# A change to a kernel

A Trainium2 kernel in Tile for eight cores. Each change is traced through the code before it is run; then its result is given, and at the end why.

## The inputs

From the reference program:

~~~python
kernel_name = 'mk_perceiver_d1_seqx_r2_171e0f'
~~~

The reference program's inputs, by name, type and shape, before any split over the cores:

~~~text
x: bfloat16 [16, 64, 512]
ctx_1024: bfloat16 [16, 1601, 512]
L0_xattn_Wq: bfloat16 [512, 512]
L0_xattn_Wk: bfloat16 [512, 512]
L0_xattn_Wv: bfloat16 [512, 512]
L0_xattn_Wp: bfloat16 [512, 512]
L0_xattn_bp: bfloat16 [512]
L0_attn_Wq: bfloat16 [512, 512]
L0_attn_bq: bfloat16 [512]
L0_attn_Wk: bfloat16 [512, 512]
L0_attn_bk: bfloat16 [512]
L0_attn_Wv: bfloat16 [512, 512]
L0_attn_bv: bfloat16 [512]
L0_attn_Wo: bfloat16 [512, 512]
L0_attn_bo: bfloat16 [512]
L0_ffn_W_fc: bfloat16 [2048, 512]
L0_ffn_W_proj: bfloat16 [512, 2048]
~~~

## The kernel

This version passes the check below.

~~~python
from fractions import Fraction
import ml_dtypes
import numpy as np
import concourse.bass as bass
from concourse import mybir
from concourse.kernels.custom_comms.operand import DstId, remote_transfer
from concourse.libnrt import CoreAddress, get_dma_mask_from_physical, logical_to_physical_core_id
from concourse.masks import make_identity
B3 = ("core_a", "core_b", "hbm")
BF = mybir.dt.bfloat16
F32 = mybir.dt.float32
AF = mybir.ActivationFunctionType
OP = mybir.AluOpType
NH, HD, D, NQ, NK, NB = 16, 32, 512, 64, 1601, 2
FF = 2048
EPS = 1e-5
SC = HD ** -0.5
SUM_RANGE = 1e13
def input_shard_spec():
    return {"x": (B3, None, None), "ctx_1024": (B3, None, None)}
def lif_thresholds(beta=Fraction(9, 10), thr=Fraction(1), steps=5):
    pieces = [(None, None, Fraction(0), Fraction(0), 0)]
    for _ in range(steps):
        new = []
        for lo, hi, a, c, n in pieces:
            cuts = [lo]
            if a > 0:
                t = (thr - c) / a
                if (lo is None or t > lo) and (hi is None or t < hi):
                    cuts.append(t)
            cuts.append(hi)
            for l, h in zip(cuts, cuts[1:]):
                fired = (a > 0 and l is not None and a * l + c >= thr) or (a == 0 and c > thr)
                a2, c2 = beta * a + 1, beta * c - (thr if fired else 0)
                t = (thr - c2) / a2
                if (l is None or t > l) and (h is None or t < h):
                    new.append((l, t, a2, c2, n))
                    new.append((t, h, a2, c2, n + 1))
                else:
                    new.append((l, h, a2, c2, n + (l is not None and a2 * l + c2 >= thr)))
        pieces = new
    out = []
    for (_, h, _, _, n), (l, _, _, _, m) in zip(pieces, pieces[1:]):
        assert h == l and m >= n
        out += [float(h)] * (m - n)
    assert len(out) == steps and pieces[0][4] == 0
    return out
def tables():
    bf = ml_dtypes.bfloat16
    bias = -(2.0 ** np.linspace(-4.0, -0.3, NH))[:, None] * np.arange(NQ)[None, :]
    E = np.repeat(np.exp(bias).reshape(2, 2, 4, NQ).transpose(1, 3, 0, 2).reshape(128, 8)[:, :, None], HD, axis=2).astype(bf)
    ind = np.zeros((4, 128), bf)
    ali = np.zeros((4, 4, 2, NQ), bf)
    for half in range(2):
        a = np.stack([np.stack([bias[4 * (2 * gh + half) + r] for gh in range(2)]) for r in range(4)]) / SC
        hi = a.astype(bf)
        ali[half], ali[2 + half] = hi, (a - hi.astype(np.float64)).astype(bf)
        ind[half, half * 64:half * 64 + 64] = ind[2 + half, half * 64:half * 64 + 64] = 1
    sel = np.zeros((128, 2, NQ), bf)
    for r in range(4):
        for gh in range(2):
            sel[32 * r + gh, gh, :] = 1
    return {"E": E, "ind": ind, "ali": ali, "sel": sel}
def kernel(tc, ins, outs):
    nc = tc.nc
    PS = bass.MemoryType.PSUM
    x, ctx = ins["x"], ins["ctx_1024"]
    cf = ctx.rearrange("b s d -> (b s) d")
    xf = x.rearrange("b s d -> (b s) d")
    taus = lif_thresholds()
    consts = tables()
    with (
        tc.tile_pool(name="w", bufs=1) as wp,
        tc.tile_pool(name="work", bufs=1) as wk,
        tc.tile_pool(name="pt", bufs=3) as ptp,
        tc.tile_pool(name="pm", bufs=3, space=PS) as pm,
        tc.tile_pool(name="pa", bufs=1, space=PS) as pa,
    ):
        nc.scalar.preload_act_table_set("natural_log_exp_and_others")
        def wload(name, shape=(128, 4, 512)):
            return wp.tile(list(shape), BF, name=name)
        yT = wload("yT", (128, 4, NB * NK + 14))
        ytail = wload("ytail", (128, 4, 16))
        x_all = wload("x_all", (128, 512))
        x_row = wload("x_row", (128, 2, 512))
        Wk, Wv, Wq, Wp = (wload(n) for n in ("Wk", "Wv", "Wq", "Wp"))
        aq, ak, av, ao = (wload(n) for n in ("aqT", "akT", "avT", "aoT"))
        fc = wload("fcT", (128, 4, FF))
        pj = wload("pjT", (128, 16, 512))
        bor, bvE = wload("bor", (64, 512)), wload("bvE", (128, 8, HD))
        bq, bk = (wload(n, (128, 4)) for n in ("bq", "bk"))
        E, ind, ali, sel = (wload(n, c.shape) for n, c in consts.items())
        def natural(w):
            return w.rearrange("(k p) e -> p k e", p=128)
        def tr(out, in_):
            nc.sync.dma_start_transpose(out=out, in_=in_)
        def ytr(a, b):
            tr(yT[:, :, a:b], cf[a:b, :])
        wk_in = natural(ins["L0_xattn_Wk"])
        nc.scalar.dma_start(out=Wk[:, :, 0:256], in_=wk_in[:, :, 0:256])
        ytr(0, 256)
        nc.scalar.dma_start(out=Wk[:, :, 256:512], in_=wk_in[:, :, 256:512])
        ytr(256, 512)
        nc.scalar.dma_start(out=x_all[:], in_=xf)
        nc.scalar.dma_start(out=Wv[:], in_=natural(ins["L0_xattn_Wv"]))
        ytr(512, 1024)
        nc.scalar.dma_start(out=Wq[:], in_=natural(ins["L0_xattn_Wq"]))
        for a, b in ((1024, 1616), (1616, 2128), (2128, 2640), (2640, 3200)):
            ytr(a, b)
        tr(ytail[:], cf[3186:3202, :])
        nc.gpsimd.tensor_copy(yT[:, :, 3200:3202], ytail[:, :, 14:16])
        nc.sync.dma_start(out=Wp[:], in_=natural(ins["L0_xattn_Wp"]))
        nc.sync.dma_start(out=x_row[0:64], in_=x.rearrange("b s d -> s b d"))
        for b in range(2):
            nc.sync.dma_start(out=x_row[64:128, b, :], in_=ins["L0_xattn_bp"][:].partition_broadcast(64))
        nc.sync.dma_start(out=bor[:], in_=ins["L0_attn_bo"][:].partition_broadcast(64))
        for t, (n, c) in zip((E, ind, ali, sel), consts.items()):
            nc.sync.dma_start(out=t[:], in_=nc.inline_tensor(c, name="tbl_" + n)[:])
        with nc.allow_non_contiguous_dma(reason="small bias columns"):
            for t, n in ((bq, "bq"), (bk, "bk")):
                nc.sync.dma_start(out=t[:], in_=ins["L0_attn_" + n].rearrange("(k p) -> p k", p=128))
        for h in range(2):
            for a in range(2):
                c0 = (2 * a + h) * 128
                nc.sync.dma_start(out=bvE[h * 64:(h + 1) * 64, a * 4:(a + 1) * 4, :],
                                  in_=ins["L0_attn_bv"][c0:c0 + 128].partition_broadcast(64).rearrange("p (r d) -> p r d", r=4))
        nc.gpsimd.tensor_mul(bvE[:], bvE[:], E[:])
        for t, n in ((aq, "Wq"), (ak, "Wk"), (av, "Wv"), (ao, "Wo")):
            tr(t[:], ins["L0_attn_" + n][:, :])
        for i in range(4):
            tr(fc[:, :, i * 512:(i + 1) * 512], ins["L0_ffn_W_fc"][i * 512:(i + 1) * 512, :])
        for i in range(4):
            tr(pj[:, i * 4:(i + 1) * 4, :], ins["L0_ffn_W_proj"][:, i * 512:(i + 1) * 512])
        ident = wload("ident", (128, 128))
        make_identity(nc, ident[:])
        twice = wload("twice", (128, 64))
        for h in range(2):
            nc.gpsimd.tensor_copy(twice[h * 64:(h + 1) * 64, :], ident[h * 64:(h + 1) * 64, h * 64:(h + 1) * 64])
        ones = wload("ones", (128, 32))
        nc.gpsimd.memset(ones[:], 1.0)
        epsc = wp.tile([128, 1], F32, name="epsc")
        nc.gpsimd.memset(epsc[:], EPS)
        negm = wload("negm", (128, 4, 32))
        nc.gpsimd.memset(negm[:], 0.0)
        def mm(shape, dtype=F32, tag="mm"):
            return pm.tile(list(shape), dtype, tag=tag, name=tag)
        turn = [""]
        def wtile(shape, dtype, tag):
            tag = tag + turn[0]
            return wk.tile(list(shape), dtype, tag=tag, name=tag)
        def ln_apply_T(X, mv, n, tag, then=lambda: None):
            rs = wtile([n, 2], F32, "rs")
            nc.scalar.activation(rs[:, 0:1], mv[:, 1:2], AF.Ln, bias=epsc[:n, :])
            nc.scalar.activation(rs[:, 1:2], rs[:, 0:1], AF.Exp, scale=-0.5)
            xn = wtile([n, 512], BF, "xn" + tag)
            for c in range(2):
                nc.vector.tensor_scalar(xn[:, c * 256:(c + 1) * 256], X[c], mv[:, 0:1], rs[:, 1:2], OP.subtract, OP.mult)
            then()
            yield
            tp = mm([128, 4, n], BF)
            for k in range(4):
                nc.tensor.transpose(tp[:, k, :], xn[:, k * 128:(k + 1) * 128], ident[:n, :n])
            xT = wtile([128, 4, n], BF, "xT" + tag)
            nc.vector.tensor_copy(xT[:], tp[:])
            return xT
        def recip(out, in_, tag):
            l = wtile([128, 256], F32, tag)
            nc.scalar.activation(l[:], in_, AF.Ln)
            nc.scalar.activation(out, l[:], AF.Exp, scale=-1.0)
        KT = wload("KT", (128, 4, NK))
        V = wload("V", (128, 13, 512))
        QT = wload("QT", (128, 4, 128))
        res = wload("res", (128, 2, 256))
        def kproj(b, c):
            k0 = b * NK + c * 512
            k1 = min(k0 + 512, (b + 1) * NK)
            parts = [(k0, k1)] if b or c else [(0, 256), (256, 512)]
            for g2 in ((0, 1), (2, 3)):
                for a, e in parts:
                    for g in g2:
                        p = mm([128, 512])
                        for k in range(4):
                            nc.tensor.matmul(p[:, :e - a], lhsT=Wk[:, k, g * 128:(g + 1) * 128], rhs=yT[:, k, a:e], start=k == 0, stop=k == 3)
                        (nc.scalar.copy if g == 3 else nc.vector.tensor_copy)(KT[:, g, a - b * NK:e - b * NK], p[:, :e - a])
                        yield
        def vproj(b, t):
            k0 = b * NK + t * 128
            n = min(128, (b + 1) * NK - k0)
            p = mm([128, 512])
            for k in range(4):
                nc.tensor.matmul(p[:n, :], lhsT=yT[:, k, k0:k0 + n], rhs=Wv[:, k, :], start=k == 0, stop=k == 3)
            (nc.scalar.copy if t % 2 else nc.vector.tensor_copy)(V[:n, t, :], p[:n, :])
        def scores(b, ts):
            sc = pa.tile([128, 4, 512], F32, tag="sc", name="sc")
            for i, t in enumerate(ts):
                k0 = t * 128
                n = min(128, NK - k0)
                for g in range(4):
                    for r in range(4):
                        nc.tensor.matmul(sc[:n, r, i * 256 + g * 64:i * 256 + g * 64 + 64], lhsT=KT[r * 32:(r + 1) * 32, g, k0:k0 + n],
                                         rhs=QT[r * 32:(r + 1) * 32, g, b * 64:(b + 1) * 64], start=True, stop=True, tile_position=(r * 32, 0))
            n = min(128, NK - ts[0] * 128)
            pt = ptp.tile([128, 4, 512], BF, tag="pt", name="pt")
            w = 256 * len(ts)
            nc.scalar.activation(pt[:n, :, :w], sc[:n, :, :w], AF.Exp, scale=SC)
            if len(ts) == 1:
                return pt, pt
            ps = ptp.tile([128, 4, 256], BF, tag="ps", name="ps")
            nc.vector.tensor_add(ps[:], pt[:, :, 0:256], pt[:, :, 256:512])
            return pt, ps
        def pv(b, ts, pts, acc):
            pt, ps = pts
            for i, t in enumerate(ts):
                n = min(128, NK - t * 128)
                last = t == 12
                for g in range(4):
                    for r in range(4):
                        h = 4 * g + r
                        nc.tensor.matmul(acc[r * 32:(r + 1) * 32, g * 64:(g + 1) * 64], lhsT=V[:n, t, h * 32:(h + 1) * 32],
                                         rhs=pt[:n, r, i * 256 + g * 64:i * 256 + (g + 1) * 64], start=t == 0 and g == 0, stop=last,
                                         tile_position=(0, r * 32), skip_group_check=True)
            for r in range(4):
                nc.tensor.matmul(acc[r * 32:(r + 1) * 32, 256:512], lhsT=ones[:n, :], rhs=ps[:n, r, 0:256],
                                 start=False, stop=last, tile_position=(0, r * 32), skip_group_check=True)
        accs, fill, flag_value = {}, [], []
        bad = wp.tile([128, 1], BF, name="bad")
        nc.gpsimd.memset(bad[:], 0.0)
        flag = wp.tile([1, 1], mybir.dt.int32, name="flag")
        def xattn(b):
            pend = None
            for c in range(7):
                ts = [2 * c, 2 * c + 1] if c < 6 else [12]
                if b == 0 and c < 2:
                    yield from kproj(0, c)
                elif c % 2 == 0 and (b or c > 2):
                    yield from kproj(b, c // 2)
                if b == 0 and c == 0:
                    pro = prologue()
                    for t in range(4):
                        next(pro, None)
                        vproj(b, t)
                elif b or c > 1:
                    for t in ts:
                        vproj(b, t)
                        yield
                pt = scores(b, ts)
                if pend:
                    if b not in accs:
                        accs[b] = pa.tile([128, 512], F32, tag="acc", name="acc")
                    pv(b, *pend, accs[b])
                yield c == 6 or None
                pend = (ts, pt)
            pv(b, *pend, accs[b])
            yield
        def xattn_max(b):
            nm = wtile([64, 4, 32], BF, "nm")
            nc.vector.memset(nm[:], 0.0)
            part = wtile([64, 4], F32, "part")
            for g in range(4):
                for r in range(4):
                    for j in range(4):
                        w = min(512, NK - j * 512)
                        p = mm([64, 512])
                        nc.tensor.matmul(p[:, :w], lhsT=QT[r * 32:(r + 1) * 32, g, b * 64:(b + 1) * 64], rhs=KT[r * 32:(r + 1) * 32, g, j * 512:j * 512 + w],
                                         start=True, stop=True, tile_position=(r * 32, 0))
                        nc.vector.tensor_reduce(part[:, j:j + 1], p[:, :w], mybir.AxisListType.X, OP.max)
                    nc.vector.tensor_reduce(nm[:, r, g:g + 1], part[:], mybir.AxisListType.X, OP.max, negate=True)
            mp = mm([128, 64], BF)
            nc.tensor.transpose(mp[:], nm[:].rearrange("q r c -> q (r c)"), ident[:64, :64])
            mT = wtile([128, 64], BF, "nmT")
            nc.vector.tensor_copy(mT[:], mp[:])
            qb, mb = (wtile([128, 4, 4, 64], BF, n) for n in ("qb", "mb"))
            nc.vector.memset(qb[:], 0.0)
            for r in range(4):
                nc.vector.tensor_copy(qb[r * 32:(r + 1) * 32, :, r, :], QT[r * 32:(r + 1) * 32, :, b * 64:(b + 1) * 64])
            nc.vector.tensor_tensor(mb[:], ident[:].rearrange("p (r c) -> p c r", r=4)[:, 0:4, :].unsqueeze(3).to_broadcast([128, 4, 4, 64]),
                                    mT[:].unsqueeze(1).unsqueeze(1).to_broadcast([128, 4, 4, 64]), OP.mult)
            one = wtile([128, 128], BF, "one")
            nc.vector.memset(one[:], 1.0)
            sums = pa.tile([128, 512], F32, tag="acc", name="acc")
            vals = [mm([128, 2, 256]) for _ in range(2)]
            for c in range(7):
                ts = [2 * c, 2 * c + 1] if c < 6 else [12]
                sc = pa.tile([128, 4, 512], F32, tag="sc", name="sc")
                for i, t in enumerate(ts):
                    n = min(128, NK - t * 128)
                    for g in range(4):
                        out = sc[:n, g, i * 256:(i + 1) * 256]
                        nc.tensor.matmul(out, lhsT=KT[:, g, t * 128:t * 128 + n], rhs=qb[:, g, :, :].rearrange("p r q -> p (r q)"), start=True, stop=False)
                        nc.tensor.matmul(out, lhsT=one[:, :n], rhs=mb[:, g, :, :].rearrange("p r q -> p (r q)"), start=False, stop=True)
                pt = ptp.tile([128, 4, 512], BF, tag="pt", name="pt")
                w = 256 * len(ts)
                nc.scalar.activation(pt[:n, :, :w], sc[:n, :, :w], AF.Exp, scale=SC)
                for i, t in enumerate(ts):
                    for g in range(4):
                        nc.tensor.matmul(vals[g // 2][:, g % 2, :], lhsT=V[:n, t, g * 128:(g + 1) * 128], rhs=pt[:n, g, i * 256:(i + 1) * 256],
                                         start=t == 0 and g % 2 == 0, stop=t == 12, skip_group_check=True)
                    for r in range(4):
                        nc.tensor.matmul(sums[r * 32:(r + 1) * 32, 256:512], lhsT=ones[:n, :], rhs=pt[:n, :, i * 256 + r * 64:i * 256 + (r + 1) * 64],
                                         start=t == 0, stop=t == 12, tile_position=(0, r * 32), skip_group_check=True)
            acc = wtile([128, 512], F32, "accs")
            nc.vector.tensor_copy(acc[:, 256:512], sums[:, 256:512])
            for r in range(4):
                for g in range(4):
                    nc.vector.tensor_copy(acc[r * 32:(r + 1) * 32, g * 64:(g + 1) * 64], vals[g // 2][r * 32:(r + 1) * 32, g % 2, r * 64:(r + 1) * 64])
            accs[b] = acc
        def prologue():
            st = wtile([128, 6], F32, "st")
            nc.vector.bn_stats(st[:], x_all[:])
            mv = wtile([128, 2], F32, "mv")
            nc.vector.bn_aggr(mv[:], st[:])
            xT = yield from ln_apply_T([x_all[:, 0:256], x_all[:, 256:512]], mv, 128, "a")
            yield
            p = mm([128, 4, 128])
            for g in range(4):
                for k in range(4):
                    nc.tensor.matmul(p[:, g, :], lhsT=Wq[:, k, g * 128:(g + 1) * 128], rhs=xT[:, k, :], start=k == 0, stop=k == 3)
            nc.vector.tensor_copy(QT[:], p[:])
            yield
        def two_banks(n, w):
            t = pa.tile([128, 4, 512], F32, tag="sc", name="sc")
            return [t[:n, i, 0:w] for i in range(2)]
        def out_proj(aT, W, add, split, banks=None):
            w = 512 // split
            X = banks or [mm([64, w])[:] for _ in range(split)]
            st = wtile([64, split, 6], F32, "st2")
            for c in range(split):
                nc.tensor.matmul(X[c], lhsT=twice[:], rhs=add[:, c * w:(c + 1) * w], start=True, stop=False)
            yield
            for c in range(split):
                for g in range(4):
                    nc.tensor.matmul(X[c], lhsT=aT[:, g, :], rhs=W[:, g, c * w:(c + 1) * w], start=False, stop=g == 3)
                nc.vector.bn_stats(st[:, c, :], X[c])
            mv = wtile([64, 2], F32, "mv2")
            nc.vector.bn_aggr(mv[:], st[:].rearrange("p a b -> p (a b)"))
            return [X[c * split // 2][:, c * 256 % w:c * 256 % w + 256] for c in range(2)] + X, mv
        def v4(ap):
            return ap.rearrange("p (g q) -> p g q", g=4)
        def tail(b, redo=False):
            acc = accs[b]
            aT = wtile([128, 4, 64], BF, "aT")
            rec = wtile([128, 256], F32, "rec")
            recip(rec[:], acc[:, 256:512], "lns")
            nc.vector.tensor_tensor(aT[:], v4(acc[:, 0:256]), v4(rec[:]), OP.mult)
            if not redo:
                ext = wtile([128, 2], F32, "ext")
                nc.vector.tensor_reduce(ext[:, 0:1], acc[:, 256:512], mybir.AxisListType.X, OP.max)
                nc.vector.tensor_reduce(ext[:, 1:2], acc[:, 256:512], mybir.AxisListType.X, OP.min)
                nc.vector.scalar_tensor_tensor(bad[:], ext[:, 0:1], SUM_RANGE, bad[:], OP.is_gt, OP.add)
                nc.vector.scalar_tensor_tensor(bad[:], ext[:, 1:2], 1.0 / SUM_RANGE, bad[:], OP.is_lt, OP.add)
            x1, mv = yield from out_proj(aT, Wp, x_row[:, b, :], 1, two_banks(64, 512)[:1] if b else None)
            x1s = wtile([64, 512], F32, "x1s")
            xhl = wtile([128, 512], BF, "xhl")
            n1 = yield from ln_apply_T(x1, mv, 64, "b", lambda: nc.scalar.copy(x1s[:], x1[2]))
            nc.gpsimd.tensor_add(x1s[:], x1s[:], bor[:])
            nc.gpsimd.tensor_copy(xhl[0:64, :], x1s[:])
            nc.gpsimd.tensor_sub(xhl[64:128, :], x1s[:], xhl[0:64, :])
            yield
            qk = []
            for w, bias, nm in ((aq, bq, "q2"), (ak, bk, "k2")):
                p = mm([128, 4, 64])
                for g in range(4):
                    for k in range(4):
                        nc.tensor.matmul(p[:, g, :], lhsT=w[:, k, g * 128:(g + 1) * 128], rhs=n1[:, k, :], start=k == 0, stop=k == 3)
                t = wtile([128, 4, 64], BF, nm)
                nc.vector.tensor_tensor(t[:], p[:], bias[:].unsqueeze(2).to_broadcast([128, 4, 64]), OP.add)
                qk.append(t)
            yield
            sq = pa.tile([128, 4, 512], F32, tag="sc", name="sc")
            for r in range(4):
                nc.tensor.matmul(sq[:, r, 0:128], lhsT=ind[:], rhs=ali[:, r, :, :], start=True, stop=False, skip_group_check=True)
            for g in range(4):
                for r in range(4):
                    h0 = (g % 2) * 64
                    nc.tensor.matmul(sq[h0:h0 + 64, r, (g // 2) * 64:(g // 2) * 64 + 64], lhsT=qk[0][r * 32:(r + 1) * 32, g, :], rhs=qk[1][r * 32:(r + 1) * 32, g, :],
                                     start=False, stop=True, tile_position=(r * 32, h0), skip_group_check=True)
            nc.vector.tensor_reduce(negm[:, :, 0:2], sq[:, :, 0:128].rearrange("p r (c k) -> p r c k", c=2), mybir.AxisListType.X, OP.max, negate=True)
            p = mm([128, 256])
            for k in range(4):
                for b2 in range(2):
                    nc.tensor.matmul(p[b2 * 64:(b2 + 1) * 64, :], lhsT=n1[:, k, :], rhs=av[:, k, :].rearrange("p (a b e) -> p b a e", a=2, b=2)[:, b2],
                                     start=k == 0, stop=k == 3, tile_position=(0, b2 * 64), skip_group_check=True)
            v2, v2f = wtile([128, 8, HD], BF, "v2"), wtile([128, 8, HD], F32, "v2f")
            nc.vector.tensor_tensor(v2f[:], p[:].rearrange("p (h d) -> p h d", h=8), E[:], OP.mult)
            nc.gpsimd.tensor_add(v2[:], v2f[:], bvE[:])
            yield
            mp = mm([128, 128], BF)
            nc.tensor.transpose(mp[:], negm[:].rearrange("p r c -> p (r c)"), ident[:])
            mT = wtile([128, 128], BF, "mT")
            nc.vector.tensor_copy(mT[:], mp[:])
            if b and not redo:
                nbad = mm([1, 1])
                nc.tensor.matmul(nbad[:], lhsT=bad[:], rhs=ones[:, 0:1], start=True, stop=True)
                nc.vector.tensor_copy(flag[:], nbad[:])
            sc = pa.tile([128, 4, 512], F32, tag="sc", name="sc")
            hs = [(a, b2, r) for a in range(2) for b2 in range(2) for r in range(4)]
            for a, b2, r in hs:
                nc.tensor.matmul(sc[b2 * 64:(b2 + 1) * 64, r, a * 64:(a + 1) * 64], lhsT=qk[1][r * 32:(r + 1) * 32, 2 * a + b2, :], rhs=qk[0][r * 32:(r + 1) * 32, 2 * a + b2, :],
                                 start=a == 0, stop=False, tile_position=(r * 32, b2 * 64), skip_group_check=True)
            for a, b2, r in hs:
                nc.tensor.matmul(sc[b2 * 64:(b2 + 1) * 64, r, a * 64:(a + 1) * 64], lhsT=sel[r * 32:(r + 1) * 32, a, :], rhs=mT[r * 32:(r + 1) * 32, b2 * 64:(b2 + 1) * 64],
                                 start=False, stop=True, tile_position=(r * 32, b2 * 64), skip_group_check=True)
            p2 = wtile([128, 4, 128], BF, "p2")
            nc.scalar.activation(p2[:], sc[:, :, 0:128], AF.Exp, scale=SC)
            yield
            o = pa.tile([128, 4, 512], F32, tag="sc", name="sc")
            for bank, lhs in ((2, E), (0, v2)):
                for a, b2, r in hs:
                    nc.tensor.matmul(o[r * 32:(r + 1) * 32, bank + b2, a * 64:(a + 1) * 64], lhsT=lhs[b2 * 64:(b2 + 1) * 64, a * 4 + r, :], rhs=p2[b2 * 64:(b2 + 1) * 64, r, a * 64:(a + 1) * 64],
                                     start=True, stop=True, tile_position=(b2 * 64, r * 32), skip_group_check=True)
            oT = wtile([128, 4, 64], BF, "oT")
            rec = wtile([128, 2, 128], F32, "rec2")
            ln2 = wtile([128, 2, 128], F32, "ln2")
            nc.scalar.activation(ln2[:], o[:, 2:4, 0:128], AF.Ln)
            nc.scalar.activation(rec[:], ln2[:], AF.Exp, scale=-1.0)
            nc.vector.tensor_tensor(oT[:].rearrange("p (a b) q -> p b a q", a=2), o[:, 0:2, 0:128].rearrange("p b (a q) -> p b a q", a=2),
                                    rec[:].rearrange("p b (a q) -> p b a q", a=2), OP.mult)
            x2, mv = yield from out_proj(oT, ao, xhl[:], b + 1)
            x5 = wtile([128, 256], F32, "x5")
            for c in range(2):
                nc.scalar.mul(x5[c * 64:(c + 1) * 64, :], x2[c], 5.0 if b else 1.0)
            n2 = yield from ln_apply_T(x2, mv, 64, "c")
            yield
            hT = wtile([128, 16, 64], BF, "hT")
            ys, y0 = [], []
            def ffn1(f4):
                p = mm([128, 4, 64])
                for f in range(4):
                    ff = f4 * 4 + f
                    for k in range(4):
                        nc.tensor.matmul(p[:, f, :], lhsT=fc[:, k, ff * 128:(ff + 1) * 128], rhs=n2[:, k, :], start=k == 0, stop=k == 3)
                rl = wtile([128, 4, 64], F32, "rl" + "ab"[f4 % 2])
                nc.scalar.activation(rl[:], p[:], AF.Relu)
                nc.vector.tensor_tensor(hT[:, f4 * 4:(f4 + 1) * 4, :], rl[:], p[:], OP.mult)
            def ffn2(f4):
                if f4 == 0:
                    if b == 0:
                        y0.append(mm([128, 256]))
                        ys.extend([y0[0][:, c * 128:(c + 1) * 128] for c in range(2)])
                    else:
                        ys.extend([two_banks(128, 128)[0], pa.tile([128, 128], F32, tag="acc", name="acc")[:]])
                for c, y in enumerate(ys):
                    for f in range(f4 * 4, f4 * 4 + 4):
                        for hf in range(2):
                            c0 = hf * 256 + c * 128
                            nc.tensor.matmul(y[hf * 64:(hf + 1) * 64, :], lhsT=hT[:, f, :], rhs=pj[:, f, c0:c0 + 128], start=f == 0 and (b or c) == b, stop=f == 15,
                                             tile_position=(0, hf * 64), skip_group_check=True)
            order = [(ffn1, 0), (ffn1, 1), (ffn1, 2), (ffn2, 0), (ffn2, 1), (ffn2, 2)]
            order.insert(3 if b else 6, (ffn1, 3))
            for stage, f4 in order:
                stage(f4)
                yield
            ffn2(3)
            if b == 0:
                ysb = wtile([128, 256], F32, "ysb")
                nc.scalar.copy(ysb[:], y0[0][:])
                for tau in taus:
                    spk = wtile([128, 256], F32, "spk")
                    nc.gpsimd.tensor_scalar(spk[:], ysb[:], tau, 0.2, OP.is_gt, OP.mult)
                    nc.gpsimd.tensor_add(res[:, b, :] if tau == taus[-1] else x5[:], x5[:], spk[:])
            else:
                for tau in taus:
                    for c, y in enumerate(ys):
                        xs = x5[:, c * 128:(c + 1) * 128]
                        nc.vector.scalar_tensor_tensor(xs, y, tau, xs, OP.is_gt, OP.add)
                nc.scalar.mul(res[:, b, 0:128], x5[:, 0:128], 0.2)
                nc.vector.tensor_scalar(res[:, b, 128:256], x5[:, 128:256], 0.2, None, OP.mult)
            yield
        warm = wload("warm", (128, 512))
        nc.vector.memset(warm[:], 0.0)
        every = wload("every", (128, 8, 512))
        nc.gpsimd.memset(every[:], 0.0)
        of = outs[0].rearrange("(r b) s (h c) -> h s r b c", b=2, h=2)
        def send(cc, b):
            slot = cc.sems[b]
            cs = slice(b * 256, (b + 1) * 256)
            for arm in tc.SwitchCoreId([mybir.EngineType.Pool], n=128):
                rank = arm.logical % 8
                phys = [logical_to_physical_core_id(arm.logical - rank + r, arm.node_id_4) for r in range(8)]
                if rank == 0:
                    nc.gpsimd.tensor_copy(every[:, 0, cs], res[:, b, :])
                    if b == 0:
                        cc.wait_entry_barrier(synchronizes=[every[:, 1:8, :]])
                    n = sum(get_dma_mask_from_physical(p, phys[0]).bit_count() for p in phys[1:])
                    cc.wait_inc(slot, n, acquire=[every[:, 1:8, cs]])
                else:
                    to = CoreAddress.from_physical(phys[0])
                    cc.remote_dma_fused([remote_transfer(
                        dst_ids=[DstId(rid=to.rid, pnc=to.pnc)], dma_engine_mask=get_dma_mask_from_physical(phys[rank], phys[0]),
                        remote_sem=slot.sem, src=res[:, b, :], dst=every[:, rank, cs])])
        def store(b):
            for h in range(2):
                nc.sync.dma_start(out=of[h, :, :, b, :], in_=every[h * 64:(h + 1) * 64, :, b * 256:(b + 1) * 256])
        PE = {mybir.EngineType.PE}
        with tc.manual_schedule(engines=PE):
            pw = mm([128, 512])
            for _ in range(8):
                nc.tensor.matmul(pw[:], lhsT=warm[:, 0:128], rhs=warm[:], start=True, stop=True)
            u0, u1 = xattn(0), xattn(1)
            for mark in u0:
                if mark:
                    break
            next(u1)
            next(u0)
            t0, t1 = tail(0), tail(1)
            def step(t, k):
                turn[0] = k
                more = next(t, False) is None
                turn[0] = ""
                return more
            for i, mark in enumerate(u1, 1):
                for _ in range([1, 4, 9, 10, 11, 13, 22, 24, 28].count(i)):
                    step(t0, "0")
                if mark:
                    break
            def play(seq):
                for k in seq:
                    if k in "01":
                        step((t0, t1)[int(k)], k)
                    elif k == "v":
                        flag_value.append(nc.values_load(flag[0:1, 0:1], min_val=0, max_val=512))
                    elif k == "e":
                        next(u1)
                    elif k == "f":
                        fill.append(pa.tile([128, 512], F32, tag="acc", name="acc"))
                        warmup(1)
                    else:
                        warmup(int(k[1:]))
            def warmup(n):
                for i in range(n):
                    nc.tensor.matmul(fill[-1][:, 256:512], lhsT=warm[:, 0:128], rhs=warm[:, 0:256], start=True, stop=True, skip_group_check=True)
            play("0 e 1 0 0 1 f 0 0 0 d3 1 d4 1 0 1 d2 1 0 1 v d8 1 d16".split())
        with tc.collective(replica_groups=[list(range(8))], shared_outs=[every[:, 1:8, :]], sems=2) as cc:
            with tc.If(flag_value[0] < 1) as safe:
                send(cc, 0)
                with tc.manual_schedule(engines=PE):
                    play(['1', 'f', 'd2', '1', '1', '1', '1'])
                    while step(t1, "1"):
                        pass
                send(cc, 1)
            with safe.Else():
                turn[0] = "0"
                for b in (1, 0):
                    if b == 0:
                        for c in range(4):
                            for _ in kproj(0, c):
                                pass
                        for t in range(13):
                            vproj(0, t)
                    xattn_max(b)
                    for _ in tail(b, True):
                        pass
                turn[0] = ""
                send(cc, 0)
                send(cc, 1)
        store(0)
        store(1)
~~~

## The check

Each version is built for the chip and then run in the instruction-level simulator with its race detector on. The run must end, and the outputs must be finite and agree with the reference within bounds. A version can fail by a data race, a semaphore race, a deadlock, NaN or inf, wrong values, a read of memory that it has not written, or a refusal by the build. The simulator fills memory that was never written with NaN and refuses most reads of bytes that still belong to an earlier tile. Tile gives a tile its slot at its first write; tiles of one tag take their slots in the order in which the code first writes them, while other ready work may be reordered; a deadlock over slots is found when the kernel is built. The race detector takes semaphore waits and drains, with what follows from them, as order. Queue order serves between TensorE's matmuls and transposes, except in the row-tile case below; on another engine it does not order a compute instruction's write after an earlier compute instruction's read, whatever the distance. It also counts as data races, when nothing orders them, two engines on one PSUM bank and 32-partition quadrant, reads included; two matmuls from different row tiles of one tiling mode into one bank and quadrant; and two Pool instructions in which different Q7 cores both read or both write the same 16 partitions, the cores being counted from each operand's start partition. A wait on an engine's compute instruction covers its earlier compute instructions. Most reads of SBUF or PSUM bytes last written under another tensor's name are refused, padding included.

## Change 1, to the kernel above

~~~diff
--- before.py
+++ after.py
@@ -418,11 +418,11 @@
             x2, mv = yield from out_proj(oT, ao, xhl[:], b + 1)
             x5 = wtile([128, 256], F32, "x5")
             for c in range(2):
-                nc.scalar.mul(x5[c * 64:(c + 1) * 64, :], x2[c], 5.0 if b else 1.0)
+                nc.scalar.mul(x5[c * 64:(c + 1) * 64, :], x2[c], 5.0)
             n2 = yield from ln_apply_T(x2, mv, 64, "c")
             yield
             hT = wtile([128, 16, 64], BF, "hT")
-            ys, y0 = [], []
+            ys = []
             def ffn1(f4):
                 p = mm([128, 4, 64])
                 for f in range(4):
@@ -432,38 +432,37 @@
                 rl = wtile([128, 4, 64], F32, "rl" + "ab"[f4 % 2])
                 nc.scalar.activation(rl[:], p[:], AF.Relu)
                 nc.vector.tensor_tensor(hT[:, f4 * 4:(f4 + 1) * 4, :], rl[:], p[:], OP.mult)
-            def ffn2(f4):
-                if f4 == 0:
-                    if b == 0:
-                        y0.append(mm([128, 256]))
-                        ys.extend([y0[0][:, c * 128:(c + 1) * 128] for c in range(2)])
-                    else:
-                        ys.extend([two_banks(128, 128)[0], pa.tile([128, 128], F32, tag="acc", name="acc")[:]])
-                for c, y in enumerate(ys):
+            w = 128 * (2 - b)
+            def ffn2(f4, cs):
+                if not ys:
+                    ys.extend([two_banks(128, w)[0], pa.tile([128, w], F32, tag="acc", name="acc")[:]] if b else [mm([128, w])[:]])
+                for c in cs:
                     for f in range(f4 * 4, f4 * 4 + 4):
                         for hf in range(2):
-                            c0 = hf * 256 + c * 128
-                            nc.tensor.matmul(y[hf * 64:(hf + 1) * 64, :], lhsT=hT[:, f, :], rhs=pj[:, f, c0:c0 + 128], start=f == 0 and (b or c) == b, stop=f == 15,
-                                             tile_position=(0, hf * 64), skip_group_check=True)
-            order = [(ffn1, 0), (ffn1, 1), (ffn1, 2), (ffn2, 0), (ffn2, 1), (ffn2, 2)]
-            order.insert(3 if b else 6, (ffn1, 3))
-            for stage, f4 in order:
-                stage(f4)
+                            nc.tensor.matmul(ys[c][hf * 64:(hf + 1) * 64, :], lhsT=hT[:, f, :], rhs=pj[:, f, hf * 256 + c * w:hf * 256 + (c + 1) * w],
+                                             start=f == 0, stop=f == 15, tile_position=(0, hf * 64), skip_group_check=True)
+            def lif(c, ts):
+                xs = x5[:, c * w:(c + 1) * w]
+                for tau in ts:
+                    nc.vector.scalar_tensor_tensor(xs, ys[c], tau, xs, OP.is_gt, OP.add)
+            for st in "F0 F1 F2 F3 Y0 Y1a Y2a Y3a Y1b Y2b Y3b".split() if b else "F0 F1 F2 Y0 Y1 Y2 F3 Y3".split():
+                f4 = int(st[1])
+                if st[0] == "F":
+                    ffn1(f4)
+                else:
+                    ffn2(f4, {"a": (0,), "b": (1,)}.get(st[2:], range(len(ys) or b + 1)))
+                if st == "Y3a":
+                    lif(0, taus)
+                    nc.scalar.mul(res[:, b, 0:128], x5[:, 0:128], 0.2)
+                if st not in ("Y3", "Y3b"):
+                    yield
+            if b == 0:
+                lif(0, taus[:3])
                 yield
-            ffn2(3)
-            if b == 0:
-                ysb = wtile([128, 256], F32, "ysb")
-                nc.scalar.copy(ysb[:], y0[0][:])
-                for tau in taus:
-                    spk = wtile([128, 256], F32, "spk")
-                    nc.gpsimd.tensor_scalar(spk[:], ysb[:], tau, 0.2, OP.is_gt, OP.mult)
-                    nc.gpsimd.tensor_add(res[:, b, :] if tau == taus[-1] else x5[:], x5[:], spk[:])
+                lif(0, taus[3:])
+                nc.scalar.mul(res[:, b, :], x5[:], 0.2)
             else:
-                for tau in taus:
-                    for c, y in enumerate(ys):
-                        xs = x5[:, c * 128:(c + 1) * 128]
-                        nc.vector.scalar_tensor_tensor(xs, y, tau, xs, OP.is_gt, OP.add)
-                nc.scalar.mul(res[:, b, 0:128], x5[:, 0:128], 0.2)
+                lif(1, taus)
                 nc.vector.tensor_scalar(res[:, b, 128:256], x5[:, 128:256], 0.2, None, OP.mult)
             yield
         warm = wload("warm", (128, 512))
@@ -529,7 +528,7 @@
             def warmup(n):
                 for i in range(n):
                     nc.tensor.matmul(fill[-1][:, 256:512], lhsT=warm[:, 0:128], rhs=warm[:, 0:256], start=True, stop=True, skip_group_check=True)
-            play("0 e 1 0 0 1 f 0 0 0 d3 1 d4 1 0 1 d2 1 0 1 v d8 1 d16".split())
+            play("0 e 1 0 0 1 f 0 0 0 d3 1 d4 1 0 1 d2 1 0 1 0 v d8 1 d16".split())
         with tc.collective(replica_groups=[list(range(8))], shared_outs=[every[:, 1:8, :]], sems=2) as cc:
             with tc.If(flag_value[0] < 1) as safe:
                 send(cc, 0)
~~~

### Trace

1. The hunks in order.
 - `x5` is now scaled by 5.0 for both batches (fp32 SBUF tile, tag "x5"+turn).
 - `y0` is dropped, leaving `ys = []`.
 - `ffn2` gains `cs`. New `w = 128 * (2 - b)`. Batch 0 takes one `mm` tile [128,256]; batch 1 takes bank 0 of an `sc` tile and an `acc` tile of 128 columns. The `start` flag and the `pj` columns are rewritten.
 - New `lif`, Vector spikes read straight from PSUM. The tags `ysb` and `spk` and the Pool chain go.
 - A string-driven stage list replaces `order`. Batch 0 gets one extra yield; batch 1 computes half 0 to the end before half 1.
 - `res[:, 0, :]` is now written by `nc.scalar.mul`, not by Pool.
 - `play` gains one "0" before "v".

2. Arithmetic. The old batch 0 formed x2 + 0.2·(count of y > tau). The new one forms 5·x2, adds 1.0 per threshold from `scalar_tensor_tensor(xs, ys[c], tau, xs, OP.is_gt, OP.add)`, and multiplies by 0.2: 0.2·(5·x2 + count). These are equal up to fp32 rounding, and `res` is bf16 anyway. `taus` holds five values; `taus[:3]` and `taus[3:]` cover each once. Batch 1 runs all five for c=0 and for c=1. The comparison sees the same fp32 y, since `ysb` was only a copy of it.

3. Names. `w` is already a local of `tail`, bound by the loop `for w, bias, nm in ((aq, ...` whose use ends before the FFN. `ffn2` and `lif` read it by closure after `w = 128 * (2 - b)`; no later line of `tail` rebinds it. `ffn1` does not use it. `f4` is a local of `tail`, while the functions take it as a parameter. `out_proj` has its own `w` and `st`. No use of `y0` remains.

4. `cs` by hand. `range(len(ys) or b + 1)` is evaluated before `ffn2` fills `ys`. Batch 0, Y0: len 0, so range(1). Y1 to Y3: len 1, range(1). Batch 1, Y0: range(2), so f=0..3 goes to both halves. Y1a, Y2a, Y3a give f=4..15 for c=0; Y1b, Y2b, Y3b the same for c=1. Every f from 0 to 15 comes once per half. `"Y1a"[2:]` is "a", `"Y0"[2:]` is "", which falls to the default.

5. Columns. Batch 0, c=0: hf=0 reads `pj` 0:256 and hf=1 reads 256:512. `x5[c * 64:(c + 1) * 64, :]` carries output columns c·256 on, so partitions 64..127 match hf=1. Batch 1: c=1, hf=1 reads 384:512 and meets `x5[64:128, 128:256]`. Shapes agree, and N=256 or 128 stays under 512.

6. Does `start=f == 0` clear another open group? The Trainium skill's PSUM page says the clear covers one bank times the quadrants written. For batch 0, hf=0 writes quadrants 0–1 and hf=1 writes 2–3 of one tile, each with one start over all 256 columns. For batch 1 the two halves are in different tiles, hence different banks. Later writes f=1..15 carry no start and add. The tile positions (0,0) and (0,64) are column tiles with K=128, so no two row tiles meet in one bank.

7. Yield count for batch 0. Before the FFN: out_proj 1, ln 2, xhl 3, qk 4, v2 5, p2 6, out_proj 7, ln 8, after `n2` 9. Old: 7 stage yields make 16, and the last is 17. New: F0 F1 F2 Y0 Y1 Y2 F3 make 16, after `lif(0, taus[:3])` 17, the last 18. Steps supplied: `u1` yields 7+3+7+3+7+3+6 = 36, one is taken by `next(u1)`, so i runs to 35 and all nine listed steps are made. The new `play` has zeros 1+2+3+1+1+1 = 9. The total is 18, so `res[:, 0, :]` is written before "v" and before the `If`.

8. Batch 1 count. `play` makes 8 steps; inside the `If` the first '1' reaches yield 9, the four others run F0..F3, and `while step(t1, "1")` carries Y0 to the last yield and to exhaustion. `next` returns None at each yield, so the loop does not stop early. Y3b has no yield but continues into `lif(1, taus)` and the second half of `res`.

9. Slots of `mm` (3). Batch 0's y tile is now held until the second `lif`. First writes from step 13 on: y, tp (s3), two q/k tiles, F3's p, v2's p, mp, nbad, then X0 and X1 in s7. Through Y3 the holding is as before. After Y3, could X0 and X1 starve? They need the two slots other than y's; mp and nbad are freed by Vector copies whose inputs stand earlier in the PE order. Y3 precedes s7 on PE, so the `lif` instructions have all they need and free y without awaiting X. The next `mm` tile is the tp inside the `If`. No cycle arises.

10. Slots of `sc` and `acc` in batch 1. Y0 first writes `two_banks(128, 128)[0]` and then the `acc` tile, after the "f" tile's last `d2` matmul, as before. Half 0's Vector reads and scalar multiply wait on matmuls f=0..15 of c=0, all of which precede Y1b. PE goes on in the `acc` bank while Vector reads the `sc` bank, so no engine pair shares a bank.

11. Operands. `lif` has one PSUM input and one SBUF input, an immediate tau and an SBUF fp32 output in place over the same region; Vector may take one PSUM tensor. The scalar multiplies read SBUF. `x5` is written by `nc.scalar.mul` over both partition halves before any `lif`, and all of `x5[:, 0:256]` is covered.

12. Is `res` safe now that Pool no longer writes batch 0's half? Now ScalarE writes and Pool reads, through `tensor_copy` or `src=res[:, b, :]`. Both name the tile, so Tile records the dependency and emits the wait. Batch 1's half already goes from ScalarE and VectorE to the same `send`. In the `Else` branch the rewrites of `res` come before both sends and are tracked likewise. `sems=2` and the counts in `wait_inc` are untouched.

13. Weighing. No fault was found. The riskiest new access is Vector reading batch 0's y in two steps across interleaved PE work; the 18 steps before "v" and y's own bank close it. Next is `res` crossing engines into `send`, closed by the named operand. Forecast: the version should build, end and agree with the reference.

Verdict before the run: it passes the check (chance of passing: 90 in 100).

### Result

The version passed the check.

## Why change 1 passed

A near version read memory that it had not written, or went out of bounds:

~~~text
concourse.bass_interp.WorkerFailure: Worker process crashed during simulation: 1 (exit code 1)
Worker 1 raised RuntimeError: Attempt to read data for sbuf tensor res_191 (id: 36) accessed memory that's uninitialized
~~~

From that version to this one:

~~~diff
--- before.py
+++ after.py
@@ -455,5 +455,5 @@
                     lif(0, taus)
                     nc.scalar.mul(res[:, b, 0:128], x5[:, 0:128], 0.2)
-                if st != "Y3b":
+                if st not in ("Y3", "Y3b"):
                     yield
             if b == 0:
~~~

The easiest break is the count of `next` calls on `t0`: the last statement before its last yield, `nc.scalar.mul(res[:, b, :], x5[:], 0.2)`, must be reached before `send(cc, 0)` copies or sends `res[:, b, :]`. Nothing drains `t0` after `play`; only `t1` has a `while step(t1, "1")`.

Counted from the code, batch 0 of `tail` yields 9 times before the FFN, 7 times in the stage list (Y3 is skipped), once after `lif(0, taus[:3])` and once at the end: 18. The steps given are 9 in the `u1` loop, whose `i` reaches 35, and 9 zeros in the new `play` string: 18.

The near version had `if st != "Y3b":`, so Y3 of batch 0 also yielded. That makes 19. The 18th step then stopped at the yield after `lif(0, taus[:3])`, and `lif(0, taus[3:])` and the `res` write were never issued on the safe path. The message agrees: a read of `res_191` met uninitialized memory; `send` is the only reader of `res`, and only batch 0's half was left unwritten. `if st not in ("Y3", "Y3b"):` removes that yield. The rule is the code's: a generator issues nothing beyond the steps it is given.

On a chip. No chip run of this version is shown, and a pass in the simulator leaves that open.

The trace in hindsight. Step 7 decided it: 18 yields against 18 steps, and both counts stand when redone (36 yields of `u1` counted, one taken beforehand, 9 + 9 steps). Step 13 names the same count as the line that closes the riskiest access. Two remarks are false without bearing on the verdict. Step 1 says that batch 1 computes half 0 to the end before half 1, but Y0 gives f=0..3 to both halves first, as step 4 has it. Step 11 says that the scalar multiplies read SBUF, which holds for those that write `res`; the one that writes `x5` reads `x2[c]` in PSUM. The other steps stand. The pass also settles step 9's doubt about `mm` slots, since a slot deadlock would have stopped the build, and step 12's doubt about `res` passing from ScalarE to the send, as far as the simulator goes.

To carry over. When a change moves yields in a generator that a fixed play string steps, recount yields against steps for each batch, and check that the last write is issued before its reader wherever nothing drains the generator.
